# A change to a kernel

A Trainium2 kernel in raw Bass. Each change is traced through the code before it is run; then its result is given, and at the end why.

## The kernel

This version passes the check below. Parts that the changes do not touch are left out, as marked.

~~~python
from contextlib import ExitStack
import numpy as np
import concourse.bass as bass
from concourse import mybir
F32 = mybir.dt.float32
F32R = mybir.dt.float32r
BF16 = mybir.dt.bfloat16
ACT = mybir.ActivationFunctionType
ALU = mybir.AluOpType
AX = mybir.AxisListType
P = 128
D = 128
T = 256
TILES = T // P
BANK = 512
RING = 4
LN_EPS = 1e-5
MASKED = -1e30
class Seq:
    def __init__(self, number, parity, of):
        self.number, self.parity, self.of = number, parity, of
        self.first = isinstance(number, int) and number == 0
    def before(self):
        return Seq(self.number - 1, 1 - self.parity, self.of)
    def tiles(self, whole):
        return whole[:, bass.ds(self.number * TILES, TILES), :]
    def tile(self, whole, t):
        return whole[:, bass.ds(self.number * TILES + t, 1), :].rearrange("p a d -> p (a d)")
def pipeline(eng, n_seq, step, stages=3):
    def at(number):
        return Seq(number, number % 2, n_seq) if 0 <= number < n_seq else None
    for s in range(4):
        step(*(at(s - stage) for stage in range(stages)))
    with eng.Fori(0, (n_seq - 4) // 2) as k:
        for s in (4, 5):
            step(*(Seq(k * 2 + (s - stage), (s - stage) % 2, n_seq) for stage in range(stages)))
    for s in range(n_seq, n_seq + stages - 1):
        step(*(at(s - stage) for stage in range(stages)))
def lagging(i, lag, units, back, done):
    return (i - lag, back) if i >= lag else (i - lag + units, done)
class Count:
    def __init__(self, sem, order, front=(), done=(), last=()):
# ... lines 43 to 49 stand in the diff
        before = sum(len(self.events(s, of)) for s in range(self.ramp))
        return before - self.ramp * len(self.order) + self.order.index(event)
    def place(self, event, seq):
        step = seq.number + self.part[event]
        if isinstance(step, int):
            return sum(len(self.events(s, seq.of)) for s in range(step)) \
                + self.events(step, seq.of).index(event)
        return step * len(self.order) + self.steady(event, seq.of)
    def done(self, event, seq):
        return self.place(event, seq) + 1
    def slot(self, event, seq, slots):
        if isinstance(seq.number, int):
            return self.place(event, seq) % slots
        odd = (seq.parity + self.part[event]) % 2
        return (odd * len(self.order) + self.steady(event, seq.of)) % slots
class Ring:
    def __init__(self, banks, filled, drained, order, front=(), done=(), last=()):
        assert 2 * len(order) % len(banks) == 0
        self.banks = banks
        self.filled = Count(filled, order, front, done, last)
        self.drained = Count(drained, order, front, done, last)
    def bank(self, job, seq):
        return self.banks[self.filled.slot(job, seq, len(self.banks))]
    def wait_free(self, pe, job, seq):
        ring = len(self.banks)
        place = self.filled.place(job, seq)
        if not (isinstance(place, int) and place < ring):
            pe.wait_ge(self.drained.sem, place - (ring - 1))
    def wait_filled(self, eng, job, seq):
# ... lines 79 to 87 stand in the diff
RSQRT = ["var", "rstd", "yvar", "yrstd"]
class Norm:
    def __init__(self, nc, ctx, prefix, vec, rst, c):
        def sb(name, shape):
            return ctx.enter_context(nc.sbuf_tensor(prefix + name, shape, F32))
        self.nc, self.vec, self.rst, self.c = nc, vec, rst, c
        self.stats = {"": sb("stats", [P, TILES, 6]), "y": sb("ystats", [P, TILES, 6])}
        self.mv = {"": sb("mv", [P, TILES, 2]), "y": sb("ymv", [P, TILES, 2])}
        self.var = {"": sb("var", [P, TILES]), "y": sb("yvar", [P, TILES])}
        self.rstd = {"": sb("rstd", [P, TILES]), "y": sb("yrstd", [P, TILES])}
        self.xn = sb("xn", [P, TILES, D])
        self.yn = sb("yn", [P, TILES, D])
    def rsqrt(self, pool, which, seq):
        nc, vec, rst = self.nc, self.vec, self.rst
        pool.wait_ge(vec.sem, vec.done(which + "mv1", seq))
        nc.gpsimd.tensor_tensor(self.var[which][:, :], self.mv[which][:, :, 1], self.c["eps"][:, 0:TILES],
                                ALU.add)\
            .then_inc(rst.sem, 1)
        pool.wait_ge(rst.sem, rst.done(which + "var", seq))
        nc.gpsimd.tensor_tensor(self.rstd[which][:, :], self.var[which][:, :],
                                self.c["minus_half"][:, 0:TILES], ALU.pow).then_inc(rst.sem, 1)
    def moments(self, dve, which, seq, tiles):
        nc, vec = self.nc, self.vec
        for t in range(TILES):
            nc.vector.bn_stats(self.stats[which][:, t], tiles[t]).then_inc(vec.sem, 1)
        wait_apart(nc, dve, self.c, vec.sem, vec.done(f"{which}stats{TILES - 1}", seq))
        for t in range(TILES):
            nc.vector.bn_aggr(self.mv[which][:, t], self.stats[which][:, t]).then_inc(vec.sem, 1)
    def scaled(self, which, t, out, tile):
        mv, rstd = self.mv[which], self.rstd[which]
        return self.nc.vector.tensor_scalar(out, tile, mv[:, t, 0:1], rstd[:, t:t + 1],
                                            ALU.subtract, ALU.mult)
    def pre(self, dve, seq, x, to_act):
        self.pre_moments(dve, seq, x)
        self.pre_scaled(dve, seq, x, to_act)
    def pre_moments(self, dve, seq, x):
        self.moments(dve, "", seq, [seq.tile(x, t) for t in range(TILES)])
    def pre_scaled(self, dve, seq, x, to_act, keep=None):
        dve.wait_ge(self.rst.sem, self.rst.done("rstd", seq))
        for t in range(TILES if keep is not None else 0):
            self.scaled("", t, seq.tile(keep, t), seq.tile(x, t))
        if not seq.first:
            to_act.wait_filled(dve, "xnT", seq.before())
        for t in range(TILES):
            self.scaled("", t, self.xn[:, t], seq.tile(x, t)).then_inc(self.vec.sem, 1)
# ... lines 133 to 135 left out
    def post_moments(self, dve, seq, ring, job):
        bank = ring.bank(job, seq)
        wait_apart(self.nc, dve, self.c, ring.filled.sem, ring.filled.done(job, seq))
        self.moments(dve, "y", seq, [bank[:, t * D:(t + 1) * D] for t in range(TILES)])
    def post_scaled(self, dve, seq, x, ring, job):
        nc, vec = self.nc, self.vec
        bank = ring.bank(job, seq)
        dve.wait_ge(self.rst.sem, self.rst.done("yrstd", seq))
        self.scaled("y", 0, self.yn[:, 0], bank[:, 0:D]).then_inc(vec.sem, 1)
        self.scaled("y", 1, self.yn[:, 1], bank[:, D:2 * D]).then_inc(ring.drained.sem, 1)
        dve.wait_ge(vec.sem, vec.done("yn0", seq))
        ring.wait_drained(dve, job, seq)
# ... lines 148 to 150 left out
    def post_copied_scaled(self, dve, seq, x, y):
        nc, vec = self.nc, self.vec
        dve.wait_ge(self.rst.sem, self.rst.done("yrstd", seq))
        for t in range(TILES):
            self.scaled("y", t, self.yn[:, t], y[:, t]).then_inc(vec.sem, 1)
        dve.wait_ge(vec.sem, vec.done("yn1", seq))
# ... lines 157 to 159 left out
ROWS = 32
BITS = 6
NT = 7
def token_attention(nc, n_seq, x, w, c):
    units = [f"{n}.{kind}" for n in range(GROUPS) for kind in ("i1a", "i1b", "i0")]
    turns = len(units)
    SHIFT, EXP, LAG, SLOTS, TANHS = 1, 2, 4, 6, 4
    VALUES, LATE_VALUES = {LAG + 3: "yT0", LAG + 6: "yT1"}, {LAG + 9 - turns: "yT2", LAG + 13 - turns: "yT3"}
    PROJECT = LAG + 2
    DIVIDE, BACK, OUT = LAG + 2, LAG + 4, LAG + 5
# ... lines 170 to 172 left out
    act_front = ["xnT", "right"]
    dve_front = [job for job in front_jobs if job not in act_front]
    act_order, dve_order = [], []
# ... lines 176 to 192 left out
    with ExitStack() as ctx:
        def sb(name, shape, dt=F32):
            return ctx.enter_context(nc.sbuf_tensor("t_" + name, shape, dt))
        def sem(name):
            return ctx.enter_context(nc.semaphore("t_" + name))
# ... lines 198 to 204 left out
        xnT = [sb(f"xnT{u}", [P, T]) for u in range(2)]
# ... lines 206 to 215 left out
        act_banks = [ctx.enter_context(nc.psum_tensor(f"t_act{i}", [P, BANK], F32)) for i in range(RING)]
        dve_banks = [ctx.enter_context(nc.psum_tensor(f"t_dve{i}", [P, BANK], F32)) for i in range(RING)]
        late_jobs = ["pT" + name for name in late(LAG)] + ["yT2", "yT3", "o0", "o1", "oT", "out"]
        to_act = Ring(act_banks, sem("act_filled"), sem("act_drained"), act_order, act_front, late_jobs)
        to_dve = Ring(dve_banks, sem("dve_filled"), sem("dve_drained"), dve_order, dve_front, late_jobs)
# ... lines 221 to 223 left out
        shifted = Count(sem("shifted"), in_turns(SHIFT), [], late(SHIFT))
        rounded = Count(sem("rounded"), dve_front, dve_front)
        split = Count(sem("split"), ["low"], ["low"])
        vec = Count(sem("vec"), PRE_NORM + COPIED_NORM, PRE_NORM, COPIED_NORM)
        rst = Count(sem("rst"), RSQRT, RSQRT[:2], RSQRT[2:])
        norm = Norm(nc, ctx, "t_", vec, rst, c)
# ... lines 230 to 438 left out
                nc.tensor.transpose(dve_banks[0][0:8, 0:TH], tw[:, 2, :], c["ident"][0:TH, 0:TH])\
# ... lines 440 to 560 left out
LAYERS, NH, HD = 2, 8, 64
INNER = NH * HD
WINDOW = 64
HID = 341
CHUNKS = [128, 128, 85]
# ... lines 566 to 568 left out
    tiles = n_seq * TILES
    with ExitStack() as ctx:
        def sb(name, shape):
            return ctx.enter_context(nc.sbuf_tensor("n_" + name, shape, F32))
        stats, mv = sb("stats", [P, tiles, 6]), sb("mv", [P, tiles, 2])
        var, rstd = sb("var", [P, tiles]), sb("rstd", [P, tiles])
        measured, added, inverted, written = (
            ctx.enter_context(nc.semaphore("n_" + name)) for name in ("measured", "added", "inverted", "written"))
        with nc.Block() as block:
            @block.vector
            def _(dve):
                for t in range(tiles):
                    nc.vector.bn_stats(stats[:, t], x[:, t]).then_inc(measured, 1)
                for t in range(tiles):
                    dve.wait_ge(measured, t + 1)
                    nc.vector.bn_aggr(mv[:, t], stats[:, t]).then_inc(measured, 1)
                for t in range(tiles):
                    if t % TILES == 0:
                        dve.wait_ge(inverted, t // TILES + 1)
                    nc.vector.tensor_scalar(z[:, t], x[:, t], mv[:, t, 0:1], rstd[:, t:t + 1],
                                            ALU.subtract, ALU.mult).then_inc(written, 1)
                dve.wait_ge(written, tiles)
            @block.gpsimd
            def _(pool):
                for t in range(0, tiles, TILES):
                    both = slice(t, t + TILES)
                    pool.wait_ge(measured, tiles + t + TILES)
                    nc.gpsimd.tensor_tensor(var[:, both], mv[:, both, 1], c["eps"][:, 0:TILES], ALU.add)\
                        .then_inc(added, 1)
                    pool.wait_ge(added, t // TILES + 1)
                    nc.gpsimd.tensor_tensor(rstd[:, both], var[:, both], c["minus_half"][:, 0:TILES],
                                            ALU.pow).then_inc(inverted, 1)
def window_attention(nc, n_seq, z, w, c, layer):
    entering, attending, leaving = ["zT"], ["KT", "QT", "S0", "S1", "P0", "Y0"], ["P1", "Y1", "yT0", "yT1", "out"]
# ... lines 603 to 607 left out
    SIDES, PAIRS, ONES = 2, NH // 2, HD + 1
    with ExitStack() as ctx:
        pre = f"w{layer}_"
        def sb(name, shape, dt=F32):
            return ctx.enter_context(nc.sbuf_tensor(pre + name, shape, dt))
        def sem(name):
            return ctx.enter_context(nc.semaphore(pre + name))
        def bank(name, banks):
            return ctx.enter_context(nc.psum_tensor(pre + name, [P, banks * BANK], F32))
        def ring(name, banks, order):
            return Ring(banks, sem(name + "_filled"), sem(name + "_drained"), order,
                        entering, attending, leaving)
# ... lines 620 to 622 left out
        hT = sb("hT", [P, T])
# ... lines 624 to 626 left out
        turned = {k: sb("turned" + k, [P, TILES, INNER]) for k in "KQ"}
# ... lines 628 to 634 left out
        bias = sb("bias", [P, TILES, SIDES, PAIRS])
# ... lines 636 to 651 left out
        setup, tables_done = sem("setup"), sem("tables_done")
        moved = [sem(f"moved{u}") for u in range(2)]
        def moves(seq):
            return 16 * seq.number + (32 - 16 * seq.parity)
# ... lines 656 to 660 left out
        with nc.Block() as block:
# ... lines 662 to 685 left out
                                            c["minus_half"][:, 0:TILES * NH], ALU.pow).then_inc(gps.sem, 1)
                def step(ahead, front, back, done):
                    for kind in "KQ" if front else "":
                        sin(kind, front)
                        power(kind, front)
                pipeline(pool, n_seq, step, 4)
            @block.sync
            def _(sp):
                def step(ahead, front, back, done):
                    if front:
                        short.wait_drained(sp, "V1", front)
                        u = front.parity
                        sp.dma_start(v_mid[u][0:HD, :, :], v[u][HD:P, 0, :, :]).then_inc(moved[u], 16)
                        sp.dma_start(v_mid[u][HD:P, :, :], v[u][0:HD, 1, :, :]).then_inc(moved[u], 16)
                pipeline(sp, n_seq, step, 4)
# ... lines 701 to 811 left out
            def _(act):
# ... lines 813 to 836 left out
                def exps(t, back):
# ... lines 838 to 842 left out
                    for side in range(SIDES):
                        for i in range(PAIRS):
                            h = t * NH + 2 * i + side
                            ins = nc.scalar.activation(
                                probs[:, t, side, i, :], scores[:, side, i, :], ACT.Exp,
                                bias=bias[:, t, side, i:i + 1], scale=inv["Q"][back.parity][:, h:h + 1])
# ... lines 849 to 878 left out
            def _(pe):
                def scores(t, back):
# ... lines 881 to 897 left out
                    ins.then_inc(of[job].filled.sem, 1)
                def projected(kind, front):
# ... lines 900 to 902 left out
                    at = "QKV".index(kind) * INNER
# ... lines 904 to 907 left out
                    ins.then_inc(of[kind].filled.sem, 1)
                def values_projected(t, front):
                    short.wait_free(pe, f"V{t}", front)
                    nc.tensor.matmul(short.bank(f"V{t}", front)[:, :], hT[:, t * P:(t + 1) * P],
                                     w["wqkv"][:, layer, 2 * INNER:3 * INNER], start=True, stop=True)\
                        .then_inc(short.filled.sem, 1)
                def transposed(job, seq, blocks):
# ... lines 915 to 917 left out
                        ins = nc.tensor.transpose(out[:, b * P:(b + 1) * P], block_, c["ident"][:, :])
                    ins.then_inc(of[job].filled.sem, 1)
# ... lines 920 to 925 left out
                def attended(t, done):
# ... lines 927 to 929 left out
                    if t:
                        pe.wait_ge(moved[u], moves(done))
# ... lines 932 to 944 left out
                    ins.then_inc(of[job].filled.sem, 1)
# ... lines 946 to 948 left out
                def step(ahead, front, back, done):
                    if front:
                        projected("K", front)
                    if back:
                        pe.wait_ge(turn.sem, turn.done("unit.K", back))
                        transposed("KT", back, [b for t in range(TILES) for b in columns(turned["K"][:, t, :])])
                        pe.wait_ge(turn.sem, turn.done("add.Q", back))
# ... lines 956 to 972 left out
                    if ahead:
                        pe.wait_ge(copied.sem, copied.done("z", ahead))
                        transposed("zT", ahead, [z_copy[:, t] for t in range(TILES)])
                    if back:
                        scores(1, back)
                        probs_transposed(0, back)
                    if done:
                        short.wait_free(pe, "out", done)
                        short.wait_drained(pe, "yT1", done)
                        for t in range(TILES):
                            for pair in range(PAIRS):
                                ins = nc.tensor.matmul(short.bank("out", done)[:, t * D:(t + 1) * D],
                                                       yT[:, pair, t * P:(t + 1) * P],
                                                       w["wo"][:, layer, pair, :],
                                                       start=pair == 0, stop=pair == PAIRS - 1)
                        ins.then_inc(short.filled.sem, 1)
# ... lines 989 to 1133 stand in the diff
        for layer in range(LAYERS):
            window_attention(nc, n_seq, z, w, c, layer)
            gated_mlp(nc, n_seq, x, z, w, c, layer)
LH, LD = 16, 64
def latent_attention(nc, n_seq, x, w, c):
    pairs = LH * LD // P
    units = ["0.0", "0.1", "1.0", "1.1", "1.2", "1.3", "0.2", "0.3", "1.4", "1.5", "1.6", "1.7"]
    turns = len(units) // 2
    DIVIDE, LAG, SLOTS = 1, 2, 6
    values_at, late_values_at = {4: "yT0", 5: "yT1"}, {1: "yT2", 2: "yT3"}
    last_unit = {"yT0": "1.1", "yT1": "1.3", "yT2": "1.5", "yT3": "1.7"}
    OUT = 3
    projected_at = {2: ["v0.0", "v1.0"], 3: ["v0.1", "v1.1"]}
    front_at = {1: ["xnT"], 2: ["latT"], 3: ["q0"], 4: ["k0", "q1", "k1"], 5: ["q2", "k2", "q3", "k3"]}
# ... lines 1148 to 1150 left out
    act_order, dve_order = [], []
    for i in range(turns):
        act_order += ["s" + name for name in twins(i)]
# ... lines 1154 to 1162 left out
    with ExitStack() as ctx:
        def sb(name, shape, dt=F32):
            return ctx.enter_context(nc.sbuf_tensor("l_" + name, shape, dt))
        def sem(name):
            return ctx.enter_context(nc.semaphore("l_" + name))
# ... lines 1168 to 1170 left out
        xnT = sb("xnT", [P, T])
# ... lines 1172 to 1178 left out
        act_banks = [ctx.enter_context(nc.psum_tensor(f"l_act{i}", [P, BANK], F32)) for i in range(6)]
        dve_banks = [ctx.enter_context(nc.psum_tensor(f"l_dve{i}", [P, BANK], F32)) for i in range(2)]
        to_act = Ring(act_banks, sem("act_filled"), sem("act_drained"), act_order, front_jobs,
                      late_values_at.values())
        to_dve = Ring(dve_banks, sem("dve_filled"), sem("dve_drained"), dve_order, [],
                      ["pT" + name for name in late_units] + ["out"])
        maxed = Count(sem("maxed"), units)
        turned = units[-2 * DIVIDE:] + units[:-2 * DIVIDE]
        inverted = Count(sem("inverted"), turned, [], units[-2 * DIVIDE:])
        divided = Count(sem("divided"), turned, [], units[-2 * DIVIDE:])
        vec = Count(sem("vec"), PRE_NORM + COPIED_NORM, PRE_NORM, COPIED_NORM)
        rst = Count(sem("rst"), RSQRT, RSQRT[:2], RSQRT[2:])
        norm = Norm(nc, ctx, "l_", vec, rst, c)
        with nc.Block() as block:
            @block.gpsimd
            def _(pool):
                def step(front, back, done):
                    for i in range(turns):
# ... lines 1197 to 1201 left out
                        for name in twins(j) if seq else []:
                            t, hs = unit(name)
                            at = units.index(name)
                            pool.wait_ge(inverted.sem, inverted.done(name, seq))
                            p = probs[:, at % SLOTS, :].rearrange("p (h j) -> p h j", h=len(hs))
                            nc.gpsimd.tensor_tensor(
                                p, p, sums[:, at, 0:len(hs)].unsqueeze(2)
                                .broadcast_to((P, len(hs), P * (t + 1))), ALU.mult).then_inc(divided.sem, 1)
                pipeline(pool, n_seq, step)
            @block.vector
            def _(dve):
                def step(front, back, done):
                    for i in range(turns):
# ... lines 1215 to 1224 left out
                        for name in twins(j) if seq else []:
                            at, heads = units.index(name), len(unit(name)[1])
# ... lines 1227 to 1248 left out
            def _(act):
                def exps(name, back):
                    t, hs = unit(name)
                    at, width = units.index(name), P * (t + 1)
# ... lines 1253 to 1258 left out
                    for s in range(len(hs)):
                        ins = nc.scalar.activation(
                            probs[:, at % SLOTS, s * width:(s + 1) * width],
                            bank[:, s * width:(s + 1) * width], ACT.Exp,
                            bias=neg_max[:, at, s:s + 1], accum_out=sums[:, at, s:s + 1])
# ... lines 1264 to 1397 left out
EXPERTS, EF = 8, 256
NOT_A_LOGIT, TAKEN = -3.0e38, 3.0e38
def experts_layer(nc, n_seq, x, w, c, out_dram, finished):
    turns = EXPERTS
    half = EXPERTS // 2
    LATE_SUM, SUM, XNT, ROUTER, ROUTE = 1, half + 1, 3, 4, 6
    act_order = [f"h{e}" for e in range(XNT + 1)] + ["xnT"] + [f"h{e}" for e in range(XNT + 1, EXPERTS)]
    late_outputs = ["y0.1", "y1.1"]
    dve_order = late_outputs + ["y0.0", "y1.0", "router"]
# ... lines 1407 to 1410 left out
    moments = PRE_NORM[:4]
    vec_order = moments + late_sums + PRE_NORM[4:] + COPIED_NORM + sums + places + mixes
    vec_front, vec_done = PRE_NORM + places + mixes, late_sums + COPIED_NORM
    with ExitStack() as ctx:
        def sb(name, shape, dt=F32):
            return ctx.enter_context(nc.sbuf_tensor("e_" + name, shape, dt))
        def sem(name):
            return ctx.enter_context(nc.semaphore("e_" + name))
        xnT = [sb(f"xnT{u}", [P, T]) for u in range(2)]
        hT = sb("hT", [P, 2, EF // P, T])
# ... lines 1421 to 1428 left out
        first = sb("first", [P, TILES, EXPERTS])
        weight = [sb(f"weight{u}", [P, TILES, EXPERTS]) for u in range(2)]
        acc = sb("acc", [P, TILES, D])
        act_banks = [ctx.enter_context(nc.psum_tensor(f"e_act{i}", [P, BANK], F32)) for i in range(3)]
        dve_banks = [ctx.enter_context(nc.psum_tensor(f"e_dve{i}", [P, BANK], F32)) for i in range(5)]
        to_act = Ring(act_banks, sem("act_filled"), sem("act_drained"), act_order, ["xnT"])
        to_dve = Ring(dve_banks, sem("dve_filled"), sem("dve_drained"), dve_order, ["router"], late_outputs)
        vec = Count(sem("vec"), vec_order, vec_front, vec_done)
        rst = Count(sem("rst"), RSQRT, RSQRT[:2], RSQRT[2:])
        lead_done = Count(sem("lead_done"), ["diff", "lead"], ["diff", "lead"])
        updated = Count(sem("updated"), ["x"], [], ["x"])
        norm = Norm(nc, ctx, "e_", vec, rst, c)
        setup = sem("setup")
        with nc.Block() as block:
            @block.gpsimd
            def _(pool):
                nc.gpsimd.memset(logits[:, :, EXPERTS:], NOT_A_LOGIT).then_inc(setup, 1)
                nc.gpsimd.memset(pair[:, :, 2:], NOT_A_LOGIT).then_inc(setup, 1)
                def step(front, back, done):
                    if front:
                        norm.rsqrt(pool, "", front)
                    if done:
                        norm.rsqrt(pool, "y", done)
                    if front:
                        pool.wait_ge(vec.sem, vec.done("best1", front))
                        nc.gpsimd.tensor_tensor(diff[:, :], best[:, :, 0], best[:, :, 1], ALU.subtract)\
                            .then_inc(lead_done.sem, 1)
                pipeline(pool, n_seq, step)
# ... lines 1457 to 1509 left out
                def step(front, back, done):
                    if front:
                        norm.pre_moments(dve, front, x)
                    if done:
                        add_outputs(1, done)
                    if front:
                        norm.pre_scaled(dve, front, x, to_act)
                    if done:
                        wait_apart(nc, dve, c, to_dve.drained.sem, to_dve.drained.done("y1.1", done))
                        norm.post_copied_moments(dve, done, acc)
                        norm.post_copied_scaled(dve, done, x, acc).then_inc(updated.sem, 1)
                    if back:
                        add_outputs(0, back)
                    if front:
                        choose(front)
                        mix(front)
                pipeline(dve, n_seq, step)
            @block.scalar
            def _(act):
                def step(front, back, done):
                    for i in range(turns):
# ... lines 1531 to 1535 left out
                        if front and i == XNT:
                            to_act.wait_filled(act, "xnT", front)
# ... lines 1538 to 1545 left out
            def _(pe):
                def hidden(e, back):
# ... lines 1548 to 1552 left out
                    ins.then_inc(to_act.filled.sem, 1)
                def output(e, seq):
                    to_act.wait_drained(pe, f"h{e}", seq)
                    for t in range(TILES):
# ... lines 1557 to 1564 left out
                        if e % half == half - 1:
                            ins.then_inc(to_dve.filled.sem, 1)
                def step(front, back, done):
                    for i in range(turns):
                        if back:
                            if i == 0:
                                to_act.wait_drained(pe, "xnT", back)
# ... lines 1572 to 1575 left out
                        if front and i == XNT:
                            to_act.wait_free(pe, "xnT", front)
                            for t in range(TILES):
                                pe.wait_ge(vec.sem, vec.done(f"xn{t}", front))
                                ins = nc.tensor.transpose(to_act.bank("xnT", front)[:, t * P:(t + 1) * P],
                                                          norm.xn[:, t], c["ident"][:, :])
                            ins.then_inc(to_act.filled.sem, 1)
                        if front and i == ROUTER:
                            to_act.wait_drained(pe, "xnT", front)
# ... lines 1585 to 1590 left out
                            ins.then_inc(to_dve.filled.sem, 1)
                pipeline(pe, n_seq, step)
            @block.sync
            def _(sp):
                with sp.Fori(0, n_seq) as s:
                    sp.wait_ge(updated.sem, s + 1)
                    sp.dma_start(out_dram[:, bass.ds(s * TILES, TILES), :], x[:, bass.ds(s * TILES, TILES), :])\
                        .then_inc(finished, 16)
                sp.wait_ge(finished, 16 * n_seq)
def load(nc, name, pairs):
    with nc.semaphore(name) as loaded, nc.Block() as block:
        @block.sync
        def _(sp):
            for out, source in pairs:
                sp.dma_start(out, source).then_inc(loaded, 16)
            sp.wait_ge(loaded, 16 * len(pairs))
def chip_constants(nc, ctx, d):
    def sb(name, shape, dt=F32):
        return ctx.enter_context(nc.sbuf_tensor(name, shape, dt))
    c = {
        "ident": sb("ident_sb", [P, P]),
        "ident_bf": sb("ident_bf", [P, P], BF16),
        "mask_rows": sb("mask_rows", [P, 4, P], BF16),
        "mask_cols": sb("mask_cols", [P, P], BF16),
        "mask_window": sb("mask_window", [P, SPAN], BF16),
        "pick": sb("pick_sb", [2 * LH, LH * P], F32R),
        "pick8": sb("pick8_sb", [2 * NH, NH * P], F32R),
# ... lines 1618 to 1625 stand in the diff
            return staging.enter_context(nc.sbuf_tensor(name, shape, F32))
        masks, window = st("masks_f32", [P, 2, P]), st("window_f32", [P, SPAN])
        pick, pick8 = st("pick_f32", [2 * LH, LH * P]), st("pick8_f32", [2 * NH, NH * P])
        ready = c["ready"] = ctx.enter_context(nc.semaphore("constants_ready"))
        load(nc, "constants_loaded", [
            (c["ident"][:, :], d["ident"]), (c["next"][:, :, :], d["next_mat"]),
            (masks[:, :, :], d["masks"]), (window[:, :], d["window_mat"]),
            (pick[:, :], d["pick"]), (pick8[:, :], d["pick8_mat"])])
        with nc.Block() as block:
            @block.vector
            def _(dve):
                for out, source in ((c["ident_bf"], c["ident"][:, :]),
                                    (c["mask_cols"], masks[:, 1]), (c["mask_window"], window[:, :]),
                                    (c["pick"], pick[:, :]), (c["pick8"], pick8[:, :])):
                    nc.vector.tensor_copy(out[:, :], source).then_inc(ready, 1)
                nc.vector.tensor_copy(c["mask_rows"][:, :, :],
                                      masks[:, 0].unsqueeze(1).broadcast_to((P, 4, P))).then_inc(ready, 1)
                nc.vector.memset(c["minus_half"][:, :], -0.5).then_inc(ready, 1)
                nc.vector.memset(c["eps"][:, :], LN_EPS).then_inc(ready, 1)
                nc.vector.memset(c["minus_one"][:, :], -1.0).then_inc(ready, 1)
                dve.wait_ge(ready, 9)
    return c
def token_phase(nc, n_seq, x, c, d):
    with ExitStack() as scope:
        def sb(name, shape, dt=F32):
            return scope.enter_context(nc.sbuf_tensor(name + "_sb", shape, dt))
# ... lines 1652 to 1666 left out
def ffn_phase(nc, n_seq, x, c, d):
    with ExitStack() as scope:
        def sb(name, shape, dt=F32):
            return scope.enter_context(nc.sbuf_tensor(name + "_sb", shape, dt))
# ... lines 1671 to 1674 left out
            "w1": sb("w1", [D, LAYERS, 2 * HID]),
            "w2": sb("w2", [P, LAYERS, 3, D]),
            "b1": sb("b1", [P, LAYERS, 2, 3]),
# ... lines 1678 to 1684 left out
        for layer in range(LAYERS):
# ... lines 1686 to 1693 left out
def latent_phase(nc, n_seq, x, c, d):
    with ExitStack() as scope:
        def sb(name, shape, dt=F32):
            return scope.enter_context(nc.sbuf_tensor(name + "_sb", shape, dt))
# ... lines 1698 to 1708 left out
def experts_phase(nc, n_seq, x, c, d, finished):
    with ExitStack() as scope:
        def sb(name, shape, dt=F32):
            return scope.enter_context(nc.sbuf_tensor(name + "_sb", shape, dt))
# ... lines 1713 to 1723 left out
def build(nc, n_seq, d, phases=(token_phase, ffn_phase, latent_phase)):
# ... lines 1725 to 1732 left out
def constants():
    f32 = np.float32
    row, col = np.arange(P)[:, None], np.arange(P)[None]
# ... lines 1736 to 1742 left out
    half = np.arange(0, HD, 2, dtype=f32)
# ... lines 1744 to 1781 left out
    w2 = np.zeros((P, LAYERS, 3, D), f32)
    b1 = np.zeros((P, LAYERS, 2, 3), f32)
    at = 0
    for n, rows in enumerate(CHUNKS):
# ... lines 1786 to 1810 left out
    n_seq = given["L0_attn_x"].shape[0]
# ... lines 1812 to 1818 left out
~~~

## The check

Each version is built for the chip and then run in the instruction-level simulator with its race detector on. The run must end, and the outputs must be finite and agree with the reference within bounds. A version can fail by a data race, a semaphore race, a deadlock, NaN or inf, wrong values, a read of memory that it has not written, or a refusal by the build. The simulator fills memory that was never written with NaN and refuses most reads of bytes that still belong to an earlier tile.

## Change 1, to the kernel above

~~~diff
--- before.py
+++ after.py
@@ -43,7 +43,7 @@
         self.sem, self.order = sem, list(order)
         assert len(set(self.order)) == len(self.order)
         self.part = {e: 0 if e in front else 2 if e in done else 3 if e in last else 1 for e in self.order}
-        self.ramp = 3 if last else 2
+        self.ramp = 3
     def events(self, step, of):
         return [e for e in self.order if 0 <= step - self.part[e] < of]
     def steady(self, event, of):
@@ -79,9 +79,9 @@
         eng.wait_ge(self.filled.sem, self.filled.done(job, seq))
     def wait_drained(self, eng, job, seq):
         eng.wait_ge(self.drained.sem, self.drained.done(job, seq))
-def wait_apart(nc, eng, c, sem, value):
+def wait_apart(nc, eng, c, sem, value, at=0):
     eng.wait_ge(sem, value)
-    nc.vector.tensor_copy(c["carrier"][:, 0:1], c["eps"][:, 0:1])
+    nc.vector.tensor_copy(c["carrier"][:, at:at + 1], c["eps"][:, 0:1])
 PRE_NORM = ["stats0", "stats1", "mv0", "mv1", "xn0", "xn1"]
 POST_NORM = ["ystats0", "ystats1", "ymv0", "ymv1", "yn0"]
 COPIED_NORM = POST_NORM + ["yn1"]
@@ -989,145 +989,193 @@
                     if back:
                         attended(0, back)
                 pipeline(pe, n_seq, step, 4)
+QUAD = 2 * TILES
+def quad(seq, whole):
+    return whole[:, bass.ds(seq.number * QUAD, QUAD), :]
 def gated_mlp(nc, n_seq, x, z, w, c, layer):
     last_layer = layer == LAYERS - 1
-    act_front, dve_front = ["xnT"], ["moved"]
-    act_order = ["g0", "g1", "g2"] + act_front
-    dve_order = dve_front + ["a0", "a1", "a2", "out"]
-    after = ["ystats0", "ystats1", "ymv0", "ymv1", "yn0", "yn1"] if last_layer else []
+    n_pairs = n_seq // 2
+    vec_order = ["mv"] + (["ymv"] if last_layer else []) + ["xn"] + (["yn"] if last_layer else [])
+    rst_order = ["var", "rstd"] + (["yvar", "yrstd", "x"] if last_layer else [])
+    leaving = ["ymv", "yn", "yvar", "yrstd", "x"]
+    gates, linears = [f"g{n}" for n in range(3)], [f"a{n}" for n in range(3)]
     with ExitStack() as ctx:
         pre = f"m{layer}_"
         def sb(name, shape, dt=F32):
             return ctx.enter_context(nc.sbuf_tensor(pre + name, shape, dt))
         def sem(name):
             return ctx.enter_context(nc.semaphore(pre + name))
-        h = sb("h", [P, TILES, D])
-        hT = [sb(f"hT{u}", [P, T]) for u in range(2)]
-        gate = sb("gate", [P, 3, T])
-        hidden = sb("hidden", [P, 3, T])
-        act_banks = [ctx.enter_context(nc.psum_tensor(f"{pre}act{i}", [P, BANK], F32)) for i in range(2)]
-        dve_banks = [ctx.enter_context(nc.psum_tensor(f"{pre}dve{i}", [P, BANK], F32)) for i in range(5)]
-        to_act = Ring(act_banks, sem("act_filled"), sem("act_drained"), act_order, act_front)
-        to_dve = Ring(dve_banks, sem("dve_filled"), sem("dve_drained"), dve_order, dve_front)
-        vec = Count(sem("vec"), after[:4] + PRE_NORM + after[4:], PRE_NORM, after)
-        rst = Count(sem("rst"), (RSQRT[2:] if last_layer else []) + RSQRT[:2], RSQRT[:2], RSQRT[2:])
-        own = Count(sem("own"), ["own"], ["own"])
-        norm = Norm(nc, ctx, pre, vec, rst, c)
+        def ring(name, banks, order, attending=()):
+            return Ring([ctx.enter_context(nc.psum_tensor(f"{pre}{name}{i}", [P, BANK], F32))
+                         for i in range(banks)],
+                        sem(name + "_filled"), sem(name + "_drained"), order, [], attending)
+        def count(name, order, attending=(), last=leaving):
+            return Count(sem(name), order, [], attending, last)
+        h = [sb(f"h{u}", [P, QUAD, D]) for u in range(2)]
+        stats, ystats = sb("stats", [P, QUAD, 6]), sb("ystats", [P, QUAD, 6])
+        mv, ymv = sb("mv", [P, QUAD, 2]), sb("ymv", [P, QUAD, 2])
+        var, yvar = sb("var", [P, QUAD]), sb("yvar", [P, QUAD])
+        rstd, yrstd = sb("rstd", [P, QUAD]), sb("yrstd", [P, QUAD])
+        xn, yn = sb("xn", [P, QUAD, D]), sb("yn", [P, QUAD, D])
+        hT = [sb(f"hT{u}", [P, BANK]) for u in range(2)]
+        gate = sb("gate", [P, 3, BANK])
+        hidden = sb("hidden", [P, 3, BANK])
+        gate_in = ring("g", 2, gates, gates)
+        linear_in = ring("a", 3, linears, linears)
+        turned = ring("x", 1, ["xnT"])
+        summed = ring("o", 2, ["out"], ["out"])
+        vec = count("vec", vec_order)
+        rst = count("rst", rst_order)
+        measured = count("measured", ["stats"] + (["ystats"] if last_layer else []), (), ["ystats"])
         setup = sem("setup")
+        shifted = [sem(f"shifted{u}") for u in range(2)]
+        def moves(seq):
+            return 32 * seq.number + (64 - 32 * seq.parity)
         with nc.Block() as block:
             @block.gpsimd
             def _(pool):
                 nc.gpsimd.memset(hidden[:, 2, :], 1.0).then_inc(setup, 1)
-                def step(front, back, done):
+                for u in range(2):
+                    nc.gpsimd.memset(h[u][0:1, :, D // 2:D], 0.0).then_inc(setup, 1)
+                def rsqrt(which, seq, spread, moments, out):
+                    pool.wait_ge(vec.sem, vec.done(which + "mv", seq))
+                    nc.gpsimd.tensor_tensor(spread[:, :], moments[:, :, 1], c["eps"][:, 0:QUAD], ALU.add)\
+                        .then_inc(rst.sem, 1)
+                    pool.wait_ge(rst.sem, rst.done(which + "var", seq))
+                    nc.gpsimd.tensor_tensor(out[:, :], spread[:, :], c["minus_half"][:, 0:QUAD], ALU.pow)\
+                        .then_inc(rst.sem, 1)
+                def step(ahead, front, back, done):
+                    if front:
+                        rsqrt("", front, var, mv, rstd)
                     if done and last_layer:
-                        norm.rsqrt(pool, "y", done)
-                    if front:
-                        norm.rsqrt(pool, "", front)
-                pipeline(pool, n_seq, step)
+                        rsqrt("y", done, yvar, ymv, yrstd)
+                        pool.wait_ge(vec.sem, vec.done("yn", done))
+                        nc.gpsimd.tensor_tensor(quad(done, x), quad(done, x), yn[:, :, :], ALU.add)\
+                            .then_inc(rst.sem, 1)
+                pipeline(pool, n_pairs, step, 4)
+            @block.sync
+            def _(sp):
+                sp.wait_ge(setup, 3)
+                def step(ahead, front, back, done):
+                    if ahead:
+                        u = ahead.parity
+                        if not (isinstance(ahead.number, int) and ahead.number < 2):
+                            sp.wait_ge(vec.sem, vec.done("xn", ahead.before().before()))
+                        half = slice(D // 2, D)
+                        whole = quad(ahead, z)
+                        sp.dma_start(h[u][:, :, 0:D // 2], whole[:, :, 0:D // 2]).then_inc(shifted[u], 16)
+                        sp.dma_start(h[u][1:P, :, half], whole[0:P - 1, :, half]).then_inc(shifted[u], 16)
+                        for s in range(2):
+                            ends = z[P - 1:P, bass.ds(ahead.number * QUAD + s * TILES, 1), half]
+                            sp.dma_start(h[u][0:1, s * TILES + 1:s * TILES + 2, half], ends)\
+                                .then_inc(shifted[u], 16)
+                pipeline(sp, n_pairs, step, 4)
             @block.vector
             def _(dve):
-                dve.wait_ge(setup, 1)
-                def step(front, back, done):
+                dve.wait_ge(setup, 3)
+                def moments(which, seq, tiles, groups, out):
+                    for t in range(QUAD):
+                        ins = nc.vector.bn_stats(groups[:, t], tiles[t])
+                    ins.then_inc(measured.sem, 1)
+                    wait_apart(nc, dve, c, measured.sem, measured.done(which + "stats", seq), 1 if which else 0)
+                    for t in range(QUAD):
+                        ins = nc.vector.bn_aggr(out[:, t], groups[:, t])
+                    ins.then_inc(vec.sem, 1)
+                def scaled(which, seq, out, tiles, moments_, factor):
+                    dve.wait_ge(rst.sem, rst.done(which + "rstd", seq))
+                    for t in range(QUAD):
+                        ins = nc.vector.tensor_scalar(out[:, t], tiles[t], moments_[:, t, 0:1],
+                                                      factor[:, t:t + 1], ALU.subtract, ALU.mult)
+                    ins.then_inc(vec.sem, 1)
+                def gated(n, back):
+                    rows = CHUNKS[n]
+                    linear_in.wait_filled(dve, f"a{n}", back)
+                    gate_in.wait_drained(dve, f"g{n}", back)
+                    nc.vector.scalar_tensor_tensor(
+                        hidden[0:rows, n, :], linear_in.bank(f"a{n}", back)[0:rows, :],
+                        w["b1"][0:rows, layer, 0, n:n + 1], gate[0:rows, n, :], ALU.add, ALU.mult)\
+                        .then_inc(linear_in.drained.sem, 1)
+                def step(ahead, front, back, done):
+                    if front:
+                        u = front.parity
+                        wait_apart(nc, dve, c, shifted[u], moves(front), 2)
+                        moments("", front, [h[u][:, t] for t in range(QUAD)], stats, mv)
                     if done and last_layer:
-                        wait_apart(nc, dve, c, to_dve.drained.sem, to_dve.drained.done("out", done))
-                        norm.moments(dve, "y", done, [done.tile(z, t) for t in range(TILES)])
+                        wait_apart(nc, dve, c, summed.drained.sem, summed.drained.done("out", done), 3)
+                        moments("y", done, [quad(done, z)[:, t] for t in range(QUAD)], ystats, ymv)
+                    if back:
+                        gated(0, back)
                     if front:
                         if not front.first:
-                            dve.wait_ge(vec.sem, vec.done("xn1", front.before()))
-                        nc.vector.tensor_scalar(h[:, :, 0:D // 2], front.tiles(z)[:, :, 0:D // 2], 1.0, None,
-                                                ALU.mult).then_inc(own.sem, 1)
-                        to_dve.wait_filled(dve, "moved", front)
-                        nc.vector.tensor_copy(
-                            h[:, :, D // 2:D],
-                            to_dve.bank("moved", front)[:, 0:D].rearrange("p (a d) -> p a d", a=TILES))\
-                            .then_inc(to_dve.drained.sem, 1)
-                        dve.wait_ge(own.sem, own.done("own", front))
-                        wait_apart(nc, dve, c, to_dve.drained.sem, to_dve.drained.done("moved", front))
-                        norm.moments(dve, "", front, [h[:, t] for t in range(TILES)])
-                        dve.wait_ge(rst.sem, rst.done("rstd", front))
-                        if not front.first:
-                            to_act.wait_filled(dve, "xnT", front.before())
-                        for t in range(TILES):
-                            norm.scaled("", t, norm.xn[:, t], h[:, t]).then_inc(vec.sem, 1)
+                            turned.wait_filled(dve, "xnT", front.before())
+                        scaled("", front, xn, [h[u][:, t] for t in range(QUAD)], mv, rstd)
+                    if back:
+                        gated(1, back)
                     if done and last_layer:
-                        dve.wait_ge(rst.sem, rst.done("yrstd", done))
-                        for t in range(TILES):
-                            norm.scaled("y", t, norm.yn[:, t], done.tile(z, t)).then_inc(vec.sem, 1)
-                        dve.wait_ge(vec.sem, vec.done("yn1", done))
-                        nc.vector.tensor_tensor(done.tiles(x), done.tiles(x), norm.yn[:, :, :], ALU.add)
+                        if not done.first:
+                            dve.wait_ge(rst.sem, rst.done("x", done.before()))
+                        scaled("y", done, yn, [quad(done, z)[:, t] for t in range(QUAD)], ymv, yrstd)
                     if back:
-                        for n, rows in enumerate(CHUNKS):
-                            to_dve.wait_filled(dve, f"a{n}", back)
-                            to_act.wait_drained(dve, f"g{n}", back)
-                            nc.vector.scalar_tensor_tensor(
-                                hidden[0:rows, n, :], to_dve.bank(f"a{n}", back)[0:rows, 0:T],
-                                w["b1"][0:rows, layer, 0, n:n + 1], gate[0:rows, n, :], ALU.add, ALU.mult)\
-                                .then_inc(to_dve.drained.sem, 1)
-                        to_dve.wait_filled(dve, "out", back)
+                        gated(2, back)
+                        summed.wait_filled(dve, "out", back)
                         nc.vector.tensor_tensor(
-                            back.tiles(z), back.tiles(z),
-                            to_dve.bank("out", back)[:, 0:T].rearrange("p (a d) -> p a d", a=TILES),
-                            ALU.add).then_inc(to_dve.drained.sem, 1)
-                pipeline(dve, n_seq, step)
+                            quad(back, z), quad(back, z),
+                            summed.bank("out", back)[:, :].rearrange("p (a d) -> p a d", a=QUAD),
+                            ALU.add).then_inc(summed.drained.sem, 1)
+                pipeline(dve, n_pairs, step, 4)
             @block.scalar
             def _(act):
-                def step(front, back, done):
-                    if back:
-                        for n, rows in enumerate(CHUNKS):
-                            to_act.wait_filled(act, f"g{n}", back)
-                            nc.scalar.activation(gate[0:rows, n, :], to_act.bank(f"g{n}", back)[0:rows, 0:T],
-                                                 ACT.Gelu, bias=w["b1"][0:rows, layer, 1, n:n + 1])\
-                                .then_inc(to_act.drained.sem, 1)
-                    if front:
-                        to_act.wait_filled(act, "xnT", front)
-                        nc.scalar.activation(hT[front.parity][:, :], to_act.bank("xnT", front)[:, 0:T],
+                def gelu(n, back):
+                    rows = CHUNKS[n]
+                    gate_in.wait_filled(act, f"g{n}", back)
+                    nc.scalar.activation(gate[0:rows, n, :], gate_in.bank(f"g{n}", back)[0:rows, :],
+                                         ACT.Gelu, bias=w["b1"][0:rows, layer, 1, n:n + 1])\
+                        .then_inc(gate_in.drained.sem, 1)
+                def step(ahead, front, back, done):
+                    for n in range(3) if back else []:
+                        gelu(n, back)
+                    if front:
+                        turned.wait_filled(act, "xnT", front)
+                        nc.scalar.activation(hT[front.parity][:, :], turned.bank("xnT", front)[:, :],
                                              ACT.Identity, scale=w["ln_g"][:, layer:layer + 1],
                                              bias=w["ln_b"][:, layer:layer + 1])\
-                            .then_inc(to_act.drained.sem, 1)
-                pipeline(act, n_seq, step)
+                            .then_inc(turned.drained.sem, 1)
+                pipeline(act, n_pairs, step, 4)
             @block.tensor
             def _(pe):
-                def step(front, back, done):
-                    if front:
-                        to_dve.wait_free(pe, "moved", front)
-                        bank = to_dve.bank("moved", front)
-                        for t in range(TILES):
-                            out = bank[:, t * HD:(t + 1) * HD]
-                            own, ahead = front.tile(z, t)[:, HD:D], front.tile(z, 0)[:, HD:D]
-                            ins = nc.tensor.matmul(out, c["next"][:, 0, :], own, start=True, stop=t == 0)
-                            if t == 1:
-                                ins = nc.tensor.matmul(out, c["next"][:, 1, :], ahead,
-                                                       start=False, stop=True)
-                        ins.then_inc(to_dve.filled.sem, 1)
+                def products(chunks, back):
+                    out = summed.bank("out", back)
+                    linear_in.wait_drained(pe, f"a{chunks[-1]}", back)
+                    for n in chunks:
+                        rows = CHUNKS[n] + (n == len(CHUNKS) - 1)
+                        for t in range(QUAD):
+                            ins = nc.tensor.matmul(out[:, t * D:(t + 1) * D],
+                                                   hidden[0:rows, n, t * P:(t + 1) * P],
+                                                   w["w2"][0:rows, layer, n, :], start=n == 0 and t == 0,
+                                                   stop=n == len(CHUNKS) - 1 and t == QUAD - 1)
+                    return ins
+                def step(ahead, front, back, done):
                     if back:
-                        u, col = back.parity, 0
-                        to_act.wait_drained(pe, "xnT", back)
+                        turned.wait_drained(pe, "xnT", back)
                         for n, rows in enumerate(CHUNKS):
-                            for name, ring, at in (("g", to_act, HID), ("a", to_dve, 0)):
-                                ring.wait_free(pe, f"{name}{n}", back)
-                                nc.tensor.matmul(ring.bank(f"{name}{n}", back)[0:rows, 0:T],
-                                                 w["w1"][:, layer, at + col:at + col + rows], hT[u][:, :],
-                                                 start=True, stop=True).then_inc(ring.filled.sem, 1)
-                            col += rows
-                    if front:
-                        to_act.wait_free(pe, "xnT", front)
-                        for t in range(TILES):
-                            pe.wait_ge(vec.sem, vec.done(f"xn{t}", front))
-                            ins = nc.tensor.transpose(to_act.bank("xnT", front)[:, t * P:(t + 1) * P],
-                                                      norm.xn[:, t], c["ident"][:, :])
-                        ins.then_inc(to_act.filled.sem, 1)
+                            for name, ring_, at in (("g", gate_in, HID), ("a", linear_in, 0)):
+                                ring_.wait_free(pe, f"{name}{n}", back)
+                                col = at + sum(CHUNKS[:n])
+                                nc.tensor.matmul(ring_.bank(f"{name}{n}", back)[0:rows, :],
+                                                 w["w1"][:, layer, col:col + rows], hT[back.parity][:, :],
+                                                 start=True, stop=True).then_inc(ring_.filled.sem, 1)
+                    if front:
+                        turned.wait_free(pe, "xnT", front)
+                        pe.wait_ge(vec.sem, vec.done("xn", front))
+                        for t in range(QUAD):
+                            ins = nc.tensor.transpose(turned.bank("xnT", front)[:, t * P:(t + 1) * P],
+                                                      xn[:, t], c["ident"][:, :])
+                        ins.then_inc(turned.filled.sem, 1)
                     if back:
-                        to_dve.wait_free(pe, "out", back)
-                        to_dve.wait_drained(pe, "a2", back)
-                        for t in range(TILES):
-                            for n, rows in enumerate(CHUNKS):
-                                rows = rows + (n == len(CHUNKS) - 1)
-                                ins = nc.tensor.matmul(to_dve.bank("out", back)[:, t * D:(t + 1) * D],
-                                                       hidden[0:rows, n, t * P:(t + 1) * P],
-                                                       w["w2"][0:rows, layer, n, :],
-                                                       start=n == 0, stop=n == len(CHUNKS) - 1)
-                        ins.then_inc(to_dve.filled.sem, 1)
-                pipeline(pe, n_seq, step)
+                        summed.wait_free(pe, "out", back)
+                        products([0, 1], back)
+                        products([2], back).then_inc(summed.filled.sem, 1)
+                pipeline(pe, n_pairs, step, 4)
 def ffn_layers(nc, n_seq, x, w, c):
     with nc.sbuf_tensor("z", [P, n_seq * TILES, D], F32) as z:
         normalise(nc, n_seq, x, z, c)
@@ -1618,8 +1666,8 @@
         "next": sb("next_sb", [P, 2, P]),
         "minus_half": sb("minus_half", [P, 16]),
         "minus_one": sb("minus_one", [P, 16]),
-        "eps": sb("eps", [P, TILES]),
-        "carrier": sb("carrier", [P, 1]),
+        "eps": sb("eps", [P, 2 * TILES]),
+        "carrier": sb("carrier", [P, 4]),
     }
     with ExitStack() as staging:
         def st(name, shape):
~~~

### Trace

1. The diff, hunk by hunk.
- `Count.ramp` becomes 3 for every count.
- `wait_apart` gains `at`, a column of `carrier`.
- `gated_mlp` is rewritten for quads of four tiles, `n_pairs = n_seq // 2`, four stages. The token shift moves from PE (`c["next"]`) to DMAs on `sync`. There are four rings, new counts, `shifted` semaphores, and the x update goes to Pool.
- `eps` grows to 4 columns, `carrier` to 4.

2. Does `self.ramp = 3` disturb other counts? `steady` is events in the ramp minus `ramp * len(order)`. Without `last`, parts are at most 2, so step 2 holds every event whenever at least 3 sequences exist. One more step adds `len(order)` and subtracts it again, so nothing moves.

3. Pipeline trips with `n_pairs`. The prologue does steps 0 to 3, the loop `(n_pairs - 4) // 2` pairs of steps, the epilogue the rest. This needs `n_pairs` even, hence n_seq a multiple of 4. The line setting n_seq reads an input shape that is not printed, so this stays a small open risk.

4. Count values in the last layer. `vec_order` is mv, ymv, xn, yn with parts 1, 3, 1, 3. Steps 1 and 2 hold two events each, so the ramp total is 4 and steady is 4 - 12 = -8. At step 4, mv is at place 16 - 8 = 8. By hand: 2 + 2 + 4 = 8, agreeing. DVE issues `moments("")`, `moments("y")`, `scaled("")`, `scaled("y")`: the same order. Pool issues var, rstd, yvar, yrstd, x, as `rst_order` lists. `measured` has stats then ystats, also as issued.

5. Earliest symbolic references at step 4. `vec.done("xn", ahead.before().before())` names number 2, step 3. `rst.done("x", done.before())` names number 0, step 3. `summed.drained.done("out", done)` names number 1 in part 2, step 3. All lie at or after the ramp, so the linear formula holds.

6. Ring slots. Banks are 2 + 3 + 1 + 2 = 8, exactly the PSUM of a partition. The assertion gives 6 % 2, 6 % 3, 2 % 1, 2 % 2, all 0. For `gate_in` the place is 3 * number + idx; the symbolic slot is (3 * parity - 6 + idx) % 2, which matches. `summed` alternates by number. With one bank, `turned` at place 1 waits drained >= 1: the preceding ACT read.

7. The shift by DMA. Each quad issues four DMAs on `shifted[u]`, 64 in all. `moves` gives 64, 64, 128, 128 for numbers 0 to 3, so each wait is for the full total, not an intermediate value. Could quad 2's increments fill quad 0's wait? SP first waits for xn of quad 0, which DVE issues after its wait on 64. That line excludes it, the filling that the Trainium skill's DMA page warns of for a semaphore shared in flight.

8. Which bytes of h are written? Columns 0:64 on all partitions; columns 64:128 on rows 1 to 127; row 0 of tiles 1 and 3 from `z[P - 1:P]` of tiles 0 and 2; row 0 of tiles 0 and 2 from the memset. That is a delay of one token, zero at each sequence start, with nothing unwritten. The old `c["next"]` contents are not printed, but its two terms have this structure: own tile, plus tile 0 into tile 1. Pool increments `setup` three times, and both SP and DVE wait for 3. The memset zeros are never overwritten.

9. WAR on h and z. SP refills `h[u]` after xn of two quads earlier; VectorE is strict FIFO, so the last tensor_scalar's increment covers the earlier reads. The DVE add to z for a quad comes after its `shifted` wait, so the DMA read of that quad has landed. Other quads are disjoint.

10. Single buffers `gate` and `hidden`. ACT overwrites `gate[n]` for quad q after `g{n}` is filled. PE fills that after `products([2])` of q - 1, which waited for a2 drained, so DVE has finished with gate. DVE overwrites hidden after `a{n}` of q, issued behind the products of q - 1; the skill states that matmuls complete in program order. Both close.

11. `xn`, `mv`, `rstd`. DVE waits `turned` filled for the previous quad before rewriting xn. Pool's read of mv finishes before rstd, on which `scaled` waits, so the next bn_aggr is later. Pool rewrites rstd only after the next mv, behind the preceding xn. The y set follows likewise, and `yn` waits on `rst.done("x", done.before())`. `hT` alternates, and PE reads the older copy before issuing the transposes ACT awaits.

12. PSUM flags in `products`. `start=n == 0 and t == 0` with four 128-column slices in one bank. On the PSUM page, that first matmul clears the bits of the whole bank; t = 1 to 3 at n = 0 find them clear and overwrite; n = 1 and 2 accumulate. A start per t would also have survived at n = 0, but one suffices. The ones row at partition 85 comes from `hidden[:, 2, :]`, whose memset is ordered through DVE's `setup` wait and a2 drained. Sums are right.

13. Deadlock over one middle step. PE issues g0, a0, g1, a1, then g2 needs g0 drained by ACT's first gelu, available. DVE does moments, `gated(0)`, then xn after Pool's rstd, which Pool does first. PE transposes, DVE does `gated(1)` and yn, after Pool's yrstd; Pool's x add waits for that yn only. DVE finishes `gated(2)`, PE the products, DVE the z add. ACT's identity follows its three gelus. No cycle.

14. Operands. Matmuls stream 512 fp32 columns into one bank. Pool touches only SBUF. `eps[:, 0:QUAD]` needs 4 columns and has 4, all set by memset; `carrier` columns 0 to 3 exist. SBUF growth is about 13 KiB in a scope whose total is unprinted.

15. End of block. The last x add is now on Pool with no closing wait, and the next phase reads x. Before, the last x add was on DVE, also without a closing wait, while its operand `yn` was released at scope end. Ordering therefore rests on the boundary of `nc.Block()`. The Trainium skill does not say what that boundary drains, so this stays a residual risk.

16. Weighing. No certain fault was found. The possible ones are the Pool write at the block end and an n_seq not divisible by 4. The riskiest new access is the DMA refill of `h[u]`, closed by `sp.wait_ge(vec.sem, vec.done("xn", ahead.before().before()))` with `moves`. The forecast is a pass.

Verdict before the run: it passes the check (chance of passing: 82 in 100).

### Result

The version passed the check. It also gave the right result on a Trainium2 chip.

## Why change 1 passed

A near version failed with a data race:

~~~text
RaceCondition: Single-core race (core 0)
WRITE(carrier) without proper synchronization with prior op WRITE(carrier) which is DVE instruction #3761, but this WRITE is only synchronized with DVE instructions through #3760.
Prior Instruction I-10327 : DVE TensorCopy wait:S[m1_measured]>=3 out=[dt.float32@carrier_set:[[1, 128], [1, 1]]] in=[dt.float32@eps_set:[[4, 128], [1, 1]]] 
Current Instruction I-10333 : DVE TensorCopy wait:S[m1_o_drained]>=1 out=[dt.float32@carrier_set:[[1, 128], [1, 1]]] in=[dt.float32@eps_set:[[4, 128], [1, 1]]] 
~~~

From that version to this one:

~~~diff
--- before.py
+++ after.py
@@ -80,7 +80,7 @@
     def wait_drained(self, eng, job, seq):
         eng.wait_ge(self.drained.sem, self.drained.done(job, seq))
-def wait_apart(nc, eng, c, sem, value):
+def wait_apart(nc, eng, c, sem, value, at=0):
     eng.wait_ge(sem, value)
-    nc.vector.tensor_copy(c["carrier"][:, 0:1], c["eps"][:, 0:1])
+    nc.vector.tensor_copy(c["carrier"][:, at:at + 1], c["eps"][:, 0:1])
 PRE_NORM = ["stats0", "stats1", "mv0", "mv1", "xn0", "xn1"]
 POST_NORM = ["ystats0", "ystats1", "ymv0", "ymv1", "yn0"]
@@ -1078,5 +1078,5 @@
                         ins = nc.vector.bn_stats(groups[:, t], tiles[t])
                     ins.then_inc(measured.sem, 1)
-                    wait_apart(nc, dve, c, measured.sem, measured.done(which + "stats", seq))
+                    wait_apart(nc, dve, c, measured.sem, measured.done(which + "stats", seq), 1 if which else 0)
                     for t in range(QUAD):
                         ins = nc.vector.bn_aggr(out[:, t], groups[:, t])
@@ -1099,8 +1099,8 @@
                     if front:
                         u = front.parity
-                        wait_apart(nc, dve, c, shifted[u], moves(front))
+                        wait_apart(nc, dve, c, shifted[u], moves(front), 2)
                         moments("", front, [h[u][:, t] for t in range(QUAD)], stats, mv)
                     if done and last_layer:
-                        wait_apart(nc, dve, c, summed.drained.sem, summed.drained.done("out", done))
+                        wait_apart(nc, dve, c, summed.drained.sem, summed.drained.done("out", done), 3)
                         moments("y", done, [quad(done, z)[:, t] for t in range(QUAD)], ystats, ymv)
                     if back:
@@ -1668,5 +1668,5 @@
         "minus_one": sb("minus_one", [P, 16]),
         "eps": sb("eps", [P, 2 * TILES]),
-        "carrier": sb("carrier", [P, 1]),
+        "carrier": sb("carrier", [P, 4]),
     }
     with ExitStack() as staging:
~~~

The easiest place to break is the scratch tensor `carrier`. `wait_apart` writes it with a DVE copy that increments nothing. In the last layer, step 3 runs `wait_apart` for `stats` (wait `measured >= 3`), four `bn_aggr`, then `wait_apart` on `summed.drained` (value 1). That value comes from the z add of step 2, so it says nothing of the copy just issued. The near version put both copies in `carrier[:, 0:1]`; the message names exactly this pair, synchronized only through #3760.

The line that keeps it right is `c["carrier"][:, at:at + 1]`, with columns 0 to 3 for the four copies that `gated_mlp` issues in a step. Each column is rewritten one step later. By then `scaled` has waited for `rstd` or `yrstd`; Pool incremented that after `mv` or `ymv`, whose last `bn_aggr` follows the copies on DVE.

In the old kernel one column sufficed: the next copy waited on "moved" drained, an increment by a DVE copy issued after the `ystats` copy.

The rule, that two DVE writes to the same bytes need synchronization between them, comes from the message. The Vector engine page measures stale same-engine read-after-write, not this write pair; no printed line reads `carrier`. The near version on a chip: not run.

The trace in hindsight. The forecast was right, but the deciding order was never traced: step 14 checks only that "carrier columns 0 to 3 exist". Steps 4 to 11 do close the counts, rings, shift and buffers.

Step 12 is false in "A start per t would also have survived at n = 0": each start clears the whole bank's bits, so at n = 1 the slices t = 0 to 2 would overwrite their n = 0 terms. The printed single start is right.

Step 8 is false in "The memset zeros are never overwritten": the memset covers row 0 of all four tiles, and the DMAs replace tiles 1 and 3; only tiles 0 and 2 keep zeros.

Steps 3 and 15 rested on left-out lines or unknown block behaviour; the pass settles both for the tested input, and the chip result was right.

To carry over. When a rewrite reorders calls to a helper that writes a shared scratch tile without an increment, check that before each such write a wait or an explicit drain on that engine covers the previous write of the same bytes; if the calls use separate columns, this is left to check for each column's own rewrite.
